# A change to a kernel

A Trainium2 kernel in raw Bass. Each change is traced through the code before it is run; then its result is given, and at the end why.

## The inputs

The reference program's inputs, by name, type and shape:

~~~text
x: float32 [1250, 512]
src: int32 [41250]
dst: int32 [41250]
edge_attr_512: float32 [41250, 512]
L0_gnn_virt_h: float32 [1, 512]
L0_gnn_virt_edge_index: int32 [2, 1]
L0_gnn_Wq: float32 [512, 512]
L0_gnn_Wk: float32 [512, 512]
L0_gnn_Wv: float32 [512, 512]
L0_gnn_bn_gamma: float32 [512]
L0_gnn_bn_beta: float32 [512]
L0_mix_w_qkv: float32 [512, 1536]
L0_mix_w_out: float32 [512, 512]
L0_mix_b_out: float32 [512]
L0_ffn_gate_w: float32 [8, 512]
L0_ffn_w1: float32 [8, 512, 128]
L0_ffn_b1: float32 [8, 128]
L0_ffn_w2: float32 [8, 128, 512]
L0_ffn_b2: float32 [8, 512]
L0_ffn_sw1: float32 [512, 512]
L0_ffn_sb1: float32 [512]
L0_ffn_sw2: float32 [512, 512]
L0_ffn_sb2: float32 [512]
L1_gnn_Wm: float32 [512, 512]
L1_gnn_bm: float32 [512]
L1_gnn_Wu: float32 [512, 1024]
L1_gnn_bu: float32 [512]
L1_gnn_gamma: float32 [512]
L1_gnn_beta: float32 [512]
L1_mix_qkv_w: float32 [1536, 512]
L1_mix_qkv_b: float32 [1536]
L1_mix_out_w: float32 [512, 512]
L1_mix_out_b: float32 [512]
L1_mix_ln_gamma: float32 [512]
L1_mix_ln_beta: float32 [512]
L1_ffn_attn_w: float32 [512, 1]
L1_ffn_attn_b: float32 [1]
L1_ffn_gate_w: float32 [512, 8]
L1_ffn_gate_b: float32 [8]
L1_ffn_w1: float32 [8, 512, 256]
L1_ffn_b1: float32 [8, 256]
L1_ffn_w2: float32 [8, 256, 512]
L1_ffn_b2: float32 [8, 512]
~~~

## The kernel

This version passes the check below. Parts that the changes do not touch are left out, as marked.

~~~python
import concourse.bass as bass
from concourse import mybir
from contextlib import ExitStack
import numpy as np
F32 = mybir.dt.float32
F32R = mybir.dt.float32r
BF16 = mybir.dt.bfloat16
FP16 = mybir.dt.float16
I32 = mybir.dt.int32
U32 = mybir.dt.uint32
U16 = mybir.dt.uint16
ALU = mybir.AluOpType
ACT = mybir.ActivationFunctionType
AX = mybir.AxisListType
ds = bass.ds
N = 1250
D = 512
E = 41250
H = 8
DH = D // H
P = 125
NT = N // P
NP = NT // 2
KT = D // 128
EC = 128
GC = 6
GE = GC * EC
G = -(-E // GE)
STAGE = 2 * D
POOL_LO = (0, 1, 3, 4)
EPS = 1e-5
class Kernel:
    def __init__(self, nc, ctx):
        self.nc, self.ctx = nc, ctx
        self.banks = ctx.enter_context(nc.psum_tensor("banks", [128, 8, 512], F32))
        self.sems = []
    def sem(self, name):
        self.sems.append(self.nc.alloc_semaphore(name=name))
        return self.sems[-1]
    def clear(self):
        self.nc.clear_and_free_semaphores(self.sems)
        self.nc.all_engine_barrier()
        self.sems = []
    def keep(self, name, shape, dt):
        return self.ctx.enter_context(self.nc.sbuf_tensor(name, shape, dt))
def edge_phase(k, src, dst, edge_attr, counts, esum_d, deg, ident, x_in, x, stats):
    nc = k.nc
    ctx = ExitStack()
    with ctx:
        def sb(name, shape, dt):
            return ctx.enter_context(nc.sbuf_tensor(name, shape, dt))
        SW = 418
# ... lines 53 to 94 left out
        def visits(eng, t):
            v0 = eng.value_load(tab[0:1, 0, ds(t, 1)], min_val=0, max_val=NT * G)
            v1 = eng.value_load(tab[0:1, 1, ds(t, 1)], min_val=1, max_val=NT * G)
            return v0, v1
# ... lines 99 to 145 left out
            def rows_of(t):
                act.dma_start(flat(x, t), x_in[ds(t * P, P), :]).then_inc(s_x, 16)
# ... lines 148 to 173 left out
        def _(dve):
# ... lines 175 to 177 left out
            def counts_out(t):
                dve.tensor_copy(counts[:, ds(t, 1), 0:8, :].rearrange("p t (b a) f -> p (t b) (a f)", b=2),
                                banks[:P, 4:6, 0:4 * P])
                dve.tensor_copy(counts[:, ds(t, 1), 8:NT, :].rearrange("p t a f -> p (t a f)"),
                                banks[:P, 6, 0:2 * P]).then_inc(s_tre, 1)
# ... lines 183 to 192 left out
            def link(ins):
                step[0] += 1
                ins.then_inc(s_prep, 1)
                dve.wait_ge(s_prep, step[0])
# ... lines 197 to 221 left out
            with dve.Fori(0, NT) as t:
# ... lines 223 to 237 left out
                stats.tile(dve, t, s_x)
# ... lines 239 to 280 left out
    def __init__(self, k, sb, name, pieces, stages=2):
        self.pieces, self.stages = [], stages
        for dram, hi, lo in pieces:
            rows = min(max(1, STAGE // hi.shape[-1]), hi.shape[1])
            self.pieces += [((dram, r, rows), hi[:, r:r + rows], lo[:, r:r + rows])
                            for r in range(0, hi.shape[1], rows)] if len(hi.shape) == 3 else [((dram, 0, 0), hi, lo)]
        self.stage = sb(f"{name}_stage", [128, stages, STAGE], F32)
        self.s_in = [k.sem(f"s_{name}_w_in{b}") for b in range(stages)]
        self.s_hi = k.sem(f"s_{name}_w_hi")
        self.s_lo = k.sem(f"s_{name}_w_lo")
    def view(self, n):
        hi = self.pieces[n][1]
        rows, size = hi.shape[0], hi.free_size()
        flat = self.stage[:rows, n % self.stages, 0:size]
        return flat if len(hi.shape) == 2 else flat.rearrange("p (a b) -> p a b", b=hi.shape[-1])
    def load(self, sp, *chosen, first=0, last=None):
        for n, ((dram, r, rows), _, _) in list(enumerate(self.pieces))[first:last]:
            if n >= self.stages:
                sp.wait_ge(self.s_lo, n - self.stages + 1)
            if callable(dram):
                dram = dram(*chosen)
            if rows:
                dram = dram[:, r:r + rows]
            sp.dma_start(self.view(n), dram).then_inc(self.s_in[n % self.stages], 16)
    def high(self, act):
        for n, (_, hi, _) in enumerate(self.pieces):
            act.wait_ge(self.s_in[n % self.stages], 16 * (n // self.stages + 1))
            act.copy(hi, self.view(n)).then_inc(self.s_hi, 1)
    def low(self, dve):
        for n, (_, hi, lo) in enumerate(self.pieces):
            dve.wait_ge(self.s_hi, n + 1)
            dve.tensor_tensor(lo, self.view(n), hi.bitcast(F32), ALU.subtract).then_inc(self.s_lo, 1)
    def split(self, pool):
        for n, (_, hi, lo) in enumerate(self.pieces):
            pool.wait_ge(self.s_in[n % self.stages], 16 * (n // self.stages + 1))
            pool.tensor_copy(hi, self.view(n)).then_inc(self.s_hi, 1)
            pool.wait_ge(self.s_hi, n + 1)
            pool.tensor_tensor(lo, self.view(n), hi.bitcast(F32), ALU.subtract).then_inc(self.s_lo, 1)
    def wait(self, pe, pieces=None):
        pe.wait_ge(self.s_lo, pieces or len(self.pieces))
def product(pe, out, lhs, rhs, at, terms, first=True, last=True):
    n = 0
    for term in terms:
        for a, b in ((0, 0), (0, 1), (1, 0)):
            l, r = at(lhs[a], rhs[b], term)
            n += 1
            ins = pe.matmul(out, l, r, start=first and n == 1, stop=last and n == 3 * len(terms))
    return ins
class Normed:
    def __init__(self, k, sb, name, x, mean, rstd, ident, bank, affine=None):
        self.k, self.x, self.mean, self.rstd, self.ident, self.bank = k, x, mean, rstd, ident, bank
        self.affine = affine
        self.xn = sb(f"{name}_xn", [P, 2, D], F32)
        self.hi = sb(f"{name}_hi", [128, KT, 2, P], F32R)
        self.lo = sb(f"{name}_lo", [128, KT, 2, P], F32R)
        self.s_xn = k.sem(f"s_{name}_xn")
        self.s_aff = k.sem(f"s_{name}_aff")
        self.s_xt = k.sem(f"s_{name}_xt")
        self.s_hi = k.sem(f"s_{name}_hi")
        self.s_lo = k.sem(f"s_{name}_lo")
        self.s_used = k.sem(f"s_{name}_used")
    def parts(self):
        return self.hi, self.lo
# ... lines 344 to 358 left out
    def transposes(self, pe, i):
        for h in range(2):
            pe.wait_ge(self.s_xn, 2 * i + h + 1)
            for c in range(KT):
                ins = pe.transpose(self.k.banks[:, self.bank + h, c * P:(c + 1) * P],
                                   self.xn[:, h, c * 128:(c + 1) * 128], self.ident[:P, :P])
            ins.then_inc(self.s_xt, 1)
    def psum(self, h):
        return self.k.banks[:, self.bank + h, 0:KT * P].rearrange("p (c n) -> p c n", n=P)
    def high(self, act, i):
        for h in range(2):
            act.wait_ge(self.s_xt, 2 * i + h + 1)
            act.wait_ge(self.s_used, i + 1)
            act.copy(self.hi[:, :, h, :], self.psum(h)).then_inc(self.s_hi, 1)
    def low(self, dve, i):
        for h in range(2):
            dve.wait_ge(self.s_xt, 2 * i + h + 1)
            dve.wait_ge(self.s_hi, 2 * i + h + 1)
            dve.tensor_tensor(self.lo[:, :, h, :], self.psum(h), self.hi[:, :, h, :].bitcast(F32),
                              ALU.subtract).then_inc(self.s_lo, 1)
    def wait(self, pe, i):
        pe.wait_ge(self.s_lo, 2 * i + 2)
def half_of(h):
    return lambda xt, w, c: (xt[:, c, h, :], w[:, c, :])
def feature_tile(f):
    return lambda w, xt, c: (w[:, c, f * 128:(f + 1) * 128], xt[:, c, :, :].rearrange("p h n -> p (h n)"))
def chain(eng, sem, start=0):
    n = [start]
    def link(ins):
        n[0] += 1
        ins.then_inc(sem, 1)
        eng.wait_ge(sem, n[0])
    return link
class Stats:
    def __init__(self, k, sb, name, x, mean, rstd, again=None):
        self.x, self.mean, self.rstd, self.again = x, mean, rstd, again
        self.stats = sb(f"{name}_stats", [P, NT, k.nc.vector.BN_STATS_DIM], F32)
        self.mv = sb(f"{name}_mv", [P, NT, 2], F32)
        self.var = sb(f"{name}_var", [P, 2, NT], F32)
        self.s_bn = k.sem(f"s_{name}_bn")
        self.s_ag = k.sem(f"s_{name}_ag")
        self.s_st = k.sem(f"s_{name}_st")
        self.s_sq = k.sem(f"s_{name}_sq")
    def tile(self, dve, t, landed=None):
        if landed is not None:
            dve.wait_ge(landed, t * 16 + 16)
        dve.bn_stats(flat(self.stats, t), flat(self.x, t)).then_inc(self.s_bn, 1)
    def tiles(self, dve):
        with dve.Fori(0, NT) as t:
            self.tile(dve, t)
    def finish(self, dve):
        mean, rstd, again, mv, var = self.mean, self.rstd, self.again, self.mv, self.var
        dve.wait_ge(self.s_bn, NT)
        for t in range(NT):
            dve.bn_aggr(mv[:, t, :], self.stats[:, t, :]).then_inc(self.s_ag, 1)
        dve.wait_ge(self.s_ag, NT)
        link = chain(dve, self.s_st)
        link(dve.tensor_copy(mean[:, :], mv[:, :, 0]))
        link(dve.tensor_scalar(var[:, 0, :], mv[:, :, 1], EPS, None, ALU.add))
        dve.wait_ge(self.s_sq, 1)
        link(dve.reciprocal(rstd[:, :], var[:, 1, :]))
        if again is not None:
            link(dve.tensor_tensor(var[:, 0, :], rstd[:, :], rstd[:, :], ALU.mult))
            link(dve.tensor_tensor(var[:, 0, :], var[:, 0, :], mv[:, :, 1], ALU.mult))
            link(dve.tensor_scalar(var[:, 0, :], var[:, 0, :], EPS, None, ALU.add))
            dve.wait_ge(self.s_sq, 2)
            link(dve.reciprocal(again[:, :], var[:, 1, :]))
            link(dve.tensor_tensor(again[:, :], again[:, :], rstd[:, :], ALU.mult))
    def root(self, act):
        act.wait_ge(self.s_st, 2)
        act.activation(self.var[:, 1, :], self.var[:, 0, :], ACT.Sqrt).then_inc(self.s_sq, 1)
        if self.again is not None:
            act.wait_ge(self.s_st, 6)
            act.activation(self.var[:, 1, :], self.var[:, 0, :], ACT.Sqrt).then_inc(self.s_sq, 1)
def attention_phase(k, x, y, mean, rstd, counts, counts_d, ident, Wq, Wk, Wv):
    nc = k.nc
    banks = k.banks
    with ExitStack() as ctx:
        def sb(name, shape, dt):
            return ctx.enter_context(nc.sbuf_tensor(name, shape, dt))
        kst = sb("kst", [128, H, N], F32R)
        vs = sb("vs", [P, NT, H, DH + 1], F32)
        wq = [sb(f"wq_s{a}", [128, KT, D], F32R) for a in range(2)]
        with ExitStack() as inner:
            def sbi(name, shape, dt):
                return inner.enter_context(nc.sbuf_tensor(name, shape, dt))
            wk = [sbi(f"wk_s{a}", [128, KT, D], F32R) for a in range(2)]
            wv = [sbi(f"wv_s{a}", [128, KT, D], F32R) for a in range(2)]
            w = Weights(k, sbi, "akv", [(src.rearrange("(c p) f -> p c f", p=128), t[0][:], t[1][:])
                                        for src, t in ((Wk, wk), (Wv, wv))], stages=3)
            late = Weights(k, sbi, "aq", [(Wq.rearrange("(c p) f -> p c f", p=128), wq[0][:], wq[1][:])])
            xt = Normed(k, sbi, "akv", x, mean, rstd, ident, 0)
            s_stc = k.sem("s_akv_stc")
            s_one = k.sem("s_akv_one")
            s_kp = k.sem("s_akv_kp")
            s_kh = k.sem("s_akv_kh")
            s_kl = k.sem("s_akv_kl")
            s_vp = k.sem("s_akv_vp")
            s_vc = k.sem("s_akv_vc")
            block = inner.enter_context(nc.Block())
            rows = ((0, 64), (64, 128))
            def kcols(i):
                return ds(i * 2 * P, 2 * P)
            @block.sync
            def _(sp):
                w.load(sp)
                late.load(sp)
                sp.dma_start(counts_d.rearrange("t p a d -> p t a d"), counts[:, :, :, :]).then_inc(s_stc, 16)
                sp.wait_ge(s_stc, 16)
            @block.gpsimd
            def _(pool):
                pool.memset(vs[:, :, :, DH:DH + 1], 1.0).then_inc(s_one, 1)
                late.split(pool)
            @block.tensor
            def _(pe):
                pe.sem_inc(xt.s_used, 1)
                xt.transposes(pe, 0)
                w.wait(pe, len(w.pieces) // 2)
                with pe.Fori(0, NP) as i:
                    xt.wait(pe, i)
                    xt.transposes(pe, i + 1)
                    for a in range(4):
                        pe.wait_ge(s_kl, 4 * i + a + 1)
                        product(pe, banks[:, 2 + a % 2, 0:2 * P], wk, xt.parts(), feature_tile(a),
                                range(KT)).then_inc(s_kp, 1)
                    w.wait(pe)
                    for h in range(2):
                        pe.wait_ge(s_vc, 2 * i + h + 1)
                        ins = product(pe, banks[:P, 4 + h, :], xt.parts(), wv, half_of(h), range(KT))
                        ins.then_inc(s_vp, 1)
                    pe.wait_ge(s_vp, 2 * i + 2)
                    pe.sem_inc(xt.s_used, 1)
            @block.scalar
            def _(act):
                act.sem_inc(s_vc, 2)
                xt.high(act, 0)
                w.high(act)
                act.wait_ge(s_one, 1)
                with act.Fori(0, NP) as i:
                    for a in range(4):
                        act.wait_ge(s_kp, 4 * i + a + 1)
                        for e, (r0, r1) in enumerate(rows):
                            ins = act.copy(kst[r0:r1, 2 * a + e, kcols(i)], banks[r0:r1, 2 + a % 2, 0:2 * P])
                        ins.then_inc(s_kh, 1)
                    for h in range(2):
                        act.wait_ge(s_vp, 2 * i + h + 1)
                        act.copy(vs[:, ds(2 * i + h, 1), :, 0:DH].rearrange("p a h d -> p (a h) d"),
                                 banks[:P, 4 + h, :].rearrange("p (h d) -> p h d", d=DH)).then_inc(s_vc, 1)
                    xt.high(act, i + 1)
            @block.vector
            def _(dve):
                dve.sem_inc(s_kl, 2)
                xt.rows(dve, 0)
                xt.low(dve, 0)
                w.low(dve)
                with dve.Fori(0, NP) as i:
                    xt.rows(dve, i + 1)
                    for a in range(4):
                        dve.wait_ge(s_kh, 4 * i + a + 1)
                        for e, (r0, r1) in enumerate(rows):
                            q0, q1 = rows[1 - e]
                            ins = dve.tensor_tensor(kst[q0:q1, 2 * a + e, kcols(i)], banks[r0:r1, 2 + a % 2, 0:2 * P],
                                                    kst[r0:r1, 2 * a + e, kcols(i)].bitcast(F32), ALU.subtract)
                        ins.then_inc(s_kl, 1)
                    xt.low(dve, i + 1)
        UNITS = NT // 2
        SR, ER, PR, AHEAD = 4, 4, 4, 4
        NU = H * UNITS
        QU = 2 * UNITS
        HG = H // 2
        qh = sb("qh", [128, H, 2 * P], F32R)
        ql = sb("ql", [128, H, 2 * P], F32R)
        er = sb("er", [P, ER, 2, 2 * P], F32)
        pr = sb("pr", [P, PR, 2, 2 * P], F32)
        so = sb("so", [DH + 1, 2, 2 * P], F32)
        zr = sb("zr", [P, 2, 2, HG], F32)
        on = sb("on", [P, 2, D // 2], F32)
        xt = Normed(k, sb, "att", x, mean, rstd, ident, 0)
        s_qp = k.sem("s_qp")
        s_qh = k.sem("s_qh")
        s_ql = k.sem("s_ql")
        s_s = k.sem("s_s")
        s_e = k.sem("s_e")
        s_c = k.sem("s_c")
        s_p = k.sem("s_p")
        s_av = k.sem("s_av")
        s_so = k.sem("s_so")
        s_ot = k.sem("s_ot")
        s_on = k.sem("s_on")
        s_n = k.sem("s_n")
        s_y = k.sem("s_y")
        block = ctx.enter_context(nc.Block())
        rows = ((0, 64), (64, 128))
        LO, HI = float(np.exp(np.float32(-5.0))), float(np.exp(np.float32(5.0)))
        @block.tensor
        def _(pe):
            def q_product(i, a):
                pe.wait_ge(s_ql, 4 * i + a + 1)
                product(pe, banks[:, 2, 0:2 * P], wq, xt.parts(), feature_tile(a), range(KT)).then_inc(s_qp, 1)
            def scores(i, n):
                h, u = divmod(n, UNITS)
                if n % QU == 0:
                    pe.wait_ge(s_ql, 4 * i + n // QU + 2)
                pe.wait_ge(s_e, NU * i + n + 1)
                for j in range(2):
                    cols = slice((2 * u + j) * P, (2 * u + j + 1) * P)
                    out = banks[:P, 4 + n % SR, j * 2 * P:(j + 1) * 2 * P]
                    pe.matmul(out, kst[:, h, cols], qh[:, h, :], start=True, stop=False)
                    ins = pe.matmul(out, kst[:, h, cols], ql[:, h, :], start=False, stop=True)
                ins.then_inc(s_s, 1)
            def back(i, h):
                if h == 0:
                    xt.wait(pe, i + 1)
                if h == HG:
                    pe.wait_ge(s_on, 2 * i + 2)
                pe.wait_ge(s_so, H * i + h + 3)
                for g in range(2):
                    ins = pe.transpose(banks[:P, g, h % HG * (DH + 1):(h % HG + 1) * (DH + 1)],
                                       so[:, h % 2, g * P:(g + 1) * P], ident[:DH + 1, :DH + 1])
                ins.then_inc(s_ot, 1)
            pe.sem_inc(xt.s_used, 1)
            pe.sem_inc(s_av, PR)
            xt.transposes(pe, 0)
            xt.wait(pe, 0)
            for a in range(4):
                q_product(0, a)
            pe.wait_ge(s_qp, 4)
            pe.sem_inc(xt.s_used, 1)
            for n in range(AHEAD):
                scores(0, n)
            with pe.Fori(0, NP) as i:
                for n in range(NU):
                    h, u = divmod(n, UNITS)
                    if n + AHEAD < NU:
                        scores(i, n + AHEAD)
                    else:
                        scores(i + 1, n + AHEAD - NU)
                    if n == 3:
                        pe.wait_ge(s_on, 2 * i + 1)
                        xt.transposes(pe, i + 1)
                    pe.wait_ge(s_p, NU * i + n + 1 + ER)
                    if u == 0:
                        pe.wait_ge(s_so, H * i + h + 1)
                        if h % 2 == 0:
                            pe.wait_ge(s_ql, 4 * i + h // 2 + 5)
                    for j in range(2):
                        ins = pe.matmul(banks[:DH + 1, 2 + h % 2, 0:2 * P], vs[:, 2 * u + j, h, :], pr[:, n % PR, j, :],
                                        start=u == 0 and j == 0, stop=u == UNITS - 1 and j == 1)
                    ins.then_inc(s_av, 1)
                    if n % QU == 8:
                        if n < QU:
                            xt.wait(pe, i + 1)
                        pe.wait_ge(s_so, H * i + h + 2)
                        q_product(i + 1, n // QU)
                    if h and u == 2:
                        back(i, h - 1)
                pe.wait_ge(s_qp, 4 * i + 8)
                pe.sem_inc(xt.s_used, 1)
                back(i, H - 1)
        @block.scalar
        def _(act):
            def q_high(i, a):
                act.wait_ge(s_qp, 4 * i + a + 1)
                for e, (r0, r1) in enumerate(rows):
                    for q0, q1 in rows:
                        ins = act.copy(qh[q0:q1, 2 * a + e, :], banks[r0:r1, 2, 0:2 * P])
                ins.then_inc(s_qh, 1)
            def out(i, h):
                act.wait_ge(s_av, NU * i + UNITS * (h + 1) + PR)
                if h >= 2:
                    act.wait_ge(s_ot, H * i + h - 1)
                act.copy(so[:, h % 2, :], banks[:DH + 1, 2 + h % 2, 0:2 * P]).then_inc(s_so, 1)
            act.sem_inc(s_e, SR)
            act.sem_inc(s_so, 2)
            xt.high(act, 0)
            for a in range(4):
                q_high(0, a)
            with act.Fori(0, NP) as i:
                for n in range(NU):
                    h, u = divmod(n, UNITS)
                    act.wait_ge(s_s, NU * i + n + 1)
                    act.wait_ge(s_p, NU * i + n + 1)
                    act.activation(er[:, n % ER, :, :].rearrange("p j n -> p (j n)"),
                                   banks[:P, 4 + n % SR, 0:4 * P], ACT.Exp, scale=1.0 / 8.0).then_inc(s_e, 1)
                    if n == 5:
                        xt.high(act, i + 1)
                    if n % QU == 9:
                        q_high(i + 1, n // QU)
                    if h and u == 2:
                        out(i, h - 1)
                out(i, H - 1)
        @block.vector
        def _(dve):
            def q_low(i, a):
                dve.wait_ge(s_qh, 4 * i + a + 1)
                for e, (r0, r1) in enumerate(rows):
                    for q0, q1 in rows:
                        ins = dve.tensor_tensor(ql[q0:q1, 2 * a + e, :], banks[r0:r1, 2, 0:2 * P],
                                                qh[r0:r1, 2 * a + e, :].bitcast(F32), ALU.subtract)
                ins.then_inc(s_ql, 1)
            def clip(i, n):
                dve.wait_ge(s_e, NU * i + n + 1 + SR)
                dve.tensor_scalar(er[:, n % ER, :, :], er[:, n % ER, :, :], HI, LO, ALU.min, ALU.max).then_inc(s_c, 1)
            def divide(i, q):
                dve.wait_ge(s_ot, H * i + HG * (q + 1))
                out = banks[:P, 0:2, 0:HG * (DH + 1)].rearrange("p g (h d) -> p g h d", d=DH + 1)
                first = 6 * (2 * i + q)
                dve.tensor_scalar(zr[:, 0], out[:, :, :, DH:DH + 1].rearrange("p g h d -> p g (h d)"), 1e-6, None,
                                  ALU.add).then_inc(s_n, 1)
                dve.wait_ge(s_n, first + 1)
                dve.reciprocal(zr[:, 1], zr[:, 0]).then_inc(s_n, 1)
                dve.wait_ge(s_n, first + 2)
                for g in range(2):
                    ins = dve.tensor_tensor(on[:, g, :].rearrange("p (h d) -> p h d", d=DH), out[:, g, :, 0:DH],
                                            zr[:, 1, g, :].unsqueeze(2).to_broadcast([P, HG, DH]), ALU.mult)
                    ins.then_inc(s_n, 1)
                dve.wait_ge(s_n, first + 4)
                dve.sem_inc(s_on, 1)
                dve.wait_ge(s_y, 2 * i + 2)
                for g in range(2):
                    ys = y[:, ds(2 * i + g, 1), q * (D // 2):(q + 1) * (D // 2)].rearrange("p a f -> p (a f)")
                    dve.tensor_tensor(ys, ys, on[:, g, :], ALU.add).then_inc(s_n, 1)
            dve.sem_inc(s_ql, 1)
            dve.sem_inc(s_on, 1)
            dve.sem_inc(s_p, ER)
            xt.rows(dve, 0)
            xt.low(dve, 0)
            for a in range(4):
                q_low(0, a)
            with dve.Fori(0, NP) as i:
                clip(i, 0)
                for n in range(NU):
                    h, u = divmod(n, UNITS)
                    if n + 1 < NU:
                        clip(i, n + 1)
                    dve.wait_ge(s_c, NU * i + n + 1)
                    dve.wait_ge(s_av, NU * i + n + 1)
                    cnt = counts[:, ds(2 * i, 2), 2 * u:2 * u + 2, :].rearrange("p g j d -> p j g d")
                    dve.tensor_tensor(pr[:, n % PR, :, :].rearrange("p j (g d) -> p j g d", g=2),
                                      er[:, n % ER, :, :].rearrange("p j (g d) -> p j g d", g=2), cnt,
                                      ALU.mult).then_inc(s_p, 1)
                    if n == 0:
                        xt.rows(dve, i + 1)
                    if n in (1, 2):
                        t = ds(2 * i + n - 1, 1)
                        dve.tensor_scalar(y[:, t, :].rearrange("p a f -> p (a f)"),
                                          x[:, t, :].rearrange("p a f -> p (a f)"), mean[:, t], rstd[:, t],
                                          ALU.subtract, ALU.mult).then_inc(s_y, 1)
                    if n == 5:
                        xt.low(dve, i + 1)
                    if n % QU == 9:
                        q_low(i + 1, n // QU)
                    if n == UNITS * HG + 2:
                        divide(i, 0)
                divide(i, 1)
                dve.wait_ge(s_n, 6 * (2 * i + 2))
def mix_phase(k, name, x, y, mean, rstd, ident, mask_in, head_cols, head_rows, wqkv, qkv_b, q_cols, wout, out_b, affine=None, base=None,
              norm=None):
    nc, banks = k.nc, k.banks
    with ExitStack() as ctx:
        def sb(nm, shape, dt):
            return ctx.enter_context(nc.sbuf_tensor(f"{name}_{nm}", shape, dt))
        def sem(nm):
            return k.sem(f"s_{name}_{nm}")
        kvw = [sb(f"kvw{a}", [128, KT, D], F32R) for a in range(2)]
        ks8 = [sb(f"ks8{a}", [128, KT, H], F32R) for a in range(2)]
        sel = sb("sel", [H, KT, 128], F32R)
        wq = [sb(f"wq{a}", [128, KT, D], F32R) for a in range(2)]
        bq = sb("bq", [128, KT], F32)
        rows = sb("rows", [P, 5, D], F32)
        s_row = sem("row")
        gb = (rows[:, 3, :], rows[:, 4, :]) if affine else None
        bias = qkv_b is not None
        var = sb("var", [P, D], F32) if norm else None
        with ExitStack() as inner:
            def sbi(nm, shape, dt):
                return inner.enter_context(nc.sbuf_tensor(nm, shape, dt))
            wk = [sbi(f"{name}_wk{a}", [128, KT, D], F32R) for a in range(2)]
            wv = [sbi(f"{name}_wv{a}", [128, KT, D], F32R) for a in range(2)]
            wo = sbi(f"{name}_wo", [128, KT, D], F32)
            wsrc = wqkv.rearrange("(c p) f -> p c f", p=128)
            w = Weights(k, sbi, f"{name}k", [
                (wsrc[:, :, D:2 * D], wk[0][:], wk[1][:]), (wsrc[:, :, 2 * D:3 * D], wv[0][:], wv[1][:])], stages=3)
            late = Weights(k, sbi, f"{name}l", [
                (wsrc[:, :, 0:D], wq[0][:], wq[1][:])], stages=1)
            xt = Normed(k, sbi, f"{name}k", x, mean, rstd, ident, 0, gb)
            kx = sbi(f"{name}_kx", [P, 2, 2, D], F32)
            stats = Stats(k, sbi, f"{name}s", x, base[0], base[1], again=rstd) if base else None
            kf = sbi(f"{name}_kf", [P, 2, D], F32)
            kh, kl, vh, vl = (sbi(f"{name}_{nm}", [P, 2, D], F32R) for nm in ("kh", "kl", "vh", "vl"))
            vf = sbi(f"{name}_vf", [P, 2, D], F32) if bias else None
            kb = sbi(f"{name}_kb", [P, 2, D], F32) if bias else None
            ones = sbi(f"{name}_ones", [P, 2], F32)
            kvm = sbi(f"{name}_kvm", [128, KT, 128], F32)
            ksm = sbi(f"{name}_ksm", [128, KT], F32)
            mask = sbi(f"{name}_mask", [128, 128], F32)
            ones_n = sbi(f"{name}_ones_n", [128, 128], F32) if norm else None
            ks8f = sbi(f"{name}_ks8f", [128, KT, H], F32)
            hcol = sbi(f"{name}_hcol", [128, KT, H], F32)
            hrow = sbi(f"{name}_hrow", [H, KT, 128], F32)
            s_kp, s_vp = sem("kp"), sem("vp")
            s_kb, s_vb = sem("kb"), sem("vb")
            s_ke, s_kf = sem("ke"), sem("kf")
            s_kh, s_kl, s_vh, s_vl = sem("kh"), sem("kl"), sem("vh"), sem("vl")
            s_kv = sem("kv")
            s_one, s_f, s_w, s_wh = sem("one"), sem("f"), sem("w"), sem("wh")
            s_wo = sem("wo")
            if norm:
                centre = sbi(f"{name}_centre", [P, D], F32)
                sq = sbi(f"{name}_sq", [P, 2, D], F32)
                sums_sq = sbi(f"{name}_sums_sq", [P, D], F32)
                s_ba = sem("ba")
                s_bm, s_bc = sem("bm"), sem("bc")
                s_bd, s_bs = sem("bd"), sem("bs")
                s_bv = sem("bv")
            block = inner.enter_context(nc.Block())
            @block.sync
            def _(sp):
                w.load(sp, last=2)
                sp.dma_start(rows[:, 2, :], out_b.partition_broadcast(P)).then_inc(s_row, 16)
                sp.dma_start(hcol[:, :, :], head_cols).then_inc(s_row, 16)
                sp.dma_start(mask[:, :], mask_in).then_inc(s_row, 16)
                if norm:
                    sp.dma_start(ones_n[:, :], norm[0]).then_inc(s_row, 16)
                sp.dma_start(hrow[:, :, :], head_rows).then_inc(s_row, 16)
                if norm:
                    sp.dma_start(rows[:, 0, :], norm[1].partition_broadcast(P)).then_inc(s_row, 16)
                    sp.dma_start(rows[:, 1, :], norm[2].partition_broadcast(P)).then_inc(s_row, 16)
                if affine:
                    sp.dma_start(rows[:, 3, :], affine[0].partition_broadcast(P)).then_inc(s_row, 16)
                    sp.dma_start(rows[:, 4, :], affine[1].partition_broadcast(P)).then_inc(s_row, 16)
                if bias:
                    sp.dma_start(rows[:, 0, :], qkv_b[D:2 * D].partition_broadcast(P)).then_inc(s_row, 16)
                    sp.dma_start(rows[:, 1, :], qkv_b[2 * D:3 * D].partition_broadcast(P)).then_inc(s_row, 16)
                    sp.dma_start(bq[:, :], q_cols).then_inc(s_row, 16)
                w.load(sp, first=2)
                late.load(sp)
                sp.dma_start(wo[:, :, :], wout.rearrange("(c p) f -> p c f", p=128)).then_inc(s_wo, 16)
            nrow = 64 + (48 if norm else 0) + (32 if affine else 0) + (48 if bias else 0)
            @block.gpsimd
            def _(pool):
                pool.memset(ones[:, :], 1.0).then_inc(s_one, 1)
                late.split(pool)
                if norm:
                    pool.sem_inc(s_ba, 1)
                    pool.memset(sums_sq[:, :], 0.0).then_inc(s_ba, 1)
                    with pool.Fori(0, NP) as i:
                        for h in range(2):
                            pool.wait_ge(s_ba, 2 * i + h + 2)
                            pool.wait_ge(s_bs, 2 * i + h + 1)
                            pool.tensor_tensor(sums_sq[:, :], sums_sq[:, :], sq[:, h, :], ALU.add).then_inc(s_ba, 1)
            @block.tensor
            def _(pe):
                pe.sem_inc(xt.s_used, 1)
                pe.sem_inc(s_kv, 2)
                xt.transposes(pe, 0)
                if norm:
                    pe.wait_ge(s_row, nrow)
                    for t in range(NT):
                        ins = pe.matmul(banks[:P, 2, :], ones_n[:P, :P], y[:, t, :], start=t == 0, stop=t == NT - 1)
                    ins.then_inc(s_bm, 1)
                    pe.wait_ge(s_bc, 1)
                w.wait(pe, len(w.pieces) // 2)
                pe.wait_ge(s_one, 2)
                def keys_values(i):
                    xt.wait(pe, i)
                    for h in range(2):
                        if not isinstance(i, int):
                            pe.wait_ge(s_ke, 2 * i + h + 1)
                        product(pe, banks[:P, 2 + h, :], xt.parts(), wk, half_of(h), range(KT)).then_inc(s_kp, 1)
                    w.wait(pe)
                    for h in range(2):
                        if not isinstance(i, int):
                            pe.wait_ge(s_vl, 2 * i + h + 1)
                        ins = product(pe, banks[:P, 4 + h, :], xt.parts(), wv, half_of(h), range(KT))
                        ins.then_inc(s_vp, 1)
                    pe.wait_ge(s_vp, 2 * i + 2)
                    pe.sem_inc(xt.s_used, 1)
                    xt.transposes(pe, i + 1)
                def sums(i):
                    for h in range(2):
                        pe.wait_ge(s_kl, 2 * i + h + 1)
                        pe.wait_ge(s_vl, 2 * i + h + 3)
                        for j in range(KT):
                            c = slice(128 * j, 128 * (j + 1))
                            for a, b in ((vh, kh), (vh, kl), (vl, kh)):
                                pe.matmul(banks[:, 6, c], a[:, h, c], b[:, h, c], start=False, stop=False,
                                          skip_group_check=True)
                            ins = pe.matmul(banks[:, 7, 2 * j:2 * j + 2], kf[:, h, c], ones[:, :], start=False,
                                            stop=False, skip_group_check=True)
                        ins.then_inc(s_kv, 1)
                keys_values(0)
                with pe.Fori(0, NP - 1) as i:
                    keys_values(i + 1)
                    sums(i)
                sums(NP - 1)
                if norm:
                    xt.wait(pe, NP)
                    pe.wait_ge(s_ba, NT + 2)
                    pe.matmul(banks[:P, 1, :], ones_n[:P, :P], sums_sq[:, :], start=True, stop=True).then_inc(s_bv, 1)
                for j in range(KT):
                    if j == 0:
                        pe.wait_ge(s_f, 2)
                        pe.wait_ge(s_wo, 16)
                        late.wait(pe)
                    pe.matmul(banks[:, 2 + j, :], kvm[:, j, :], wo[:, j, :], start=True, stop=True).then_inc(s_w, 1)
            @block.scalar
            def _(act):
                if stats:
                    stats.root(act)
                xt.high(act, 0)
                w.high(act)
                with act.Fori(0, NP) as i:
                    for h in range(2):
                        if bias:
                            act.wait_ge(s_kb, 2 * i + h + 1)
                            src = kb[:, h, :]
                        else:
                            act.wait_ge(s_kp, 2 * i + h + 1)
                            src = banks[:P, 2 + h, :]
                        act.activation(kx[:, h, 0, :], src, ACT.Exp)
                        act.activation(kx[:, h, 1, :], src, ACT.Relu).then_inc(s_ke, 1)
                    xt.high(act, i + 1)
                    for h in range(2):
                        act.wait_ge(s_kf, 2 * i + h + 1)
                        act.copy(kh[:, h, :], kf[:, h, :]).then_inc(s_kh, 1)
                    for h in range(2):
                        if bias:
                            act.wait_ge(s_vb, 2 * i + h + 1)
                        act.wait_ge(s_vp, 2 * i + h + 1)
                        act.wait_ge(s_kv, 2 * i + h + 1)
                        act.copy(vh[:, h, :], vf[:, h, :] if bias else banks[:P, 4 + h, :]).then_inc(s_vh, 1)
                    if norm:
                        for h in range(2):
                            act.wait_ge(s_bd, 2 * i + h + 1)
                            act.wait_ge(s_ba, 2 * i + h + 1)
                            act.activation(sq[:, h, :], flat(y, 2 * i + h), ACT.Square).then_inc(s_bs, 1)
                for j in range(KT):
                    act.wait_ge(s_w, j + 1)
                    act.copy(kvw[0][:, j, :], banks[:, 2 + j, :]).then_inc(s_wh, 1)
            @block.vector
            def _(dve):
                dve.sem_inc(s_ke, 2)
                dve.sem_inc(s_vl, 2)
                if stats:
                    stats.tiles(dve)
                    stats.finish(dve)
                dve.wait_ge(s_row, nrow)
                dve.memset(banks[:, 6:8, :], 0.0).then_inc(s_one, 1)
                xt.rows(dve, 0)
                xt.low(dve, 0)
# ... lines 910 to 983 left out
        def tile(a, t):
            return a[:, ds(t, 1), :].rearrange("p a f -> p (a f)")
        def qbank(f):
            return banks[:, 2 + f // 2, f % 2 * 2 * P:(f % 2 + 1) * 2 * P]
        def zbank(f):
            return banks[:, 4 + f // 2, f % 2 * 2 * P:(f % 2 + 1) * 2 * P]
        @block.tensor
        def _(pe):
            def q_products(i, tiles):
                for f in tiles:
                    product(pe, qbank(f), wq, xt.parts(), feature_tile(f), range(KT)).then_inc(s_qp, 1)
            def taken(i):
                pe.wait_ge(s_qp, KT * (i + 1))
                pe.sem_inc(xt.s_used, 1)
# ... lines 998 to 1027 left out
            def elu(i):
                for f in range(KT):
                    act.wait_ge(s_qp, KT * i + f // 2 * 2 + 2)
                    b = bq[:, f:f + 1] if bias else 0.0
                    act.activation(qx[:, 0, f, :], qbank(f), ACT.Exp, bias=b)
                    act.activation(qx[:, 1, f, :], qbank(f), ACT.Relu, bias=b).then_inc(s_qe, 1)
                for f in range(KT):
                    act.wait_ge(s_qf, KT * i + f + 1)
                    act.copy(qp[0][:, f, :], qf[:, f, :]).then_inc(s_qh, 1)
# ... lines 1037 to 1051 left out
            def elu(i):
                for f in range(KT):
                    dve.wait_ge(s_qe, KT * i + f + 1)
                    dve.scalar_tensor_tensor(qf[:, f, :], qx[:, 0, f, :], 1.0, qx[:, 1, f, :], ALU.min,
                                             ALU.add).then_inc(s_qf, 1)
                for f in range(KT):
                    dve.wait_ge(s_qh, KT * i + f + 1)
                    dve.tensor_tensor(qp[1][:, f, :], qf[:, f, :], qp[0][:, f, :].bitcast(F32),
                                      ALU.subtract).then_inc(s_ql, 1)
# ... lines 1061 to 1130 left out
def eps_of(name):
    return {"mix0": 1e-6, "mix1": 1e-8}[name]
def flat(a, t):
    return a[:, ds(t, 1), :].rearrange("p a f -> p (a f)")
def plain(a, b, c):
    return a[:, c, :], b[:, c, :]
def experts_phase(k, x, mean, rstd, ident, sel, gate_w, w1, sw1, w2, sw2, b1_cols, b2_rows):
    nc, banks = k.nc, k.banks
    EX, FT = 8, 12
    with ExitStack() as ctx:
        def sb(nm, shape, dt):
            return ctx.enter_context(nc.sbuf_tensor(f"moe_{nm}", shape, dt))
        def sem(nm):
            return k.sem(f"s_moe_{nm}")
# ... lines 1145 to 1184 left out
        LINKS = 22
        order = list(range(EX, FT)) + list(range(EX))
        @block.sync
        def _(sp):
            sp.dma_start(b1[:, :], b1_cols).then_inc(s_bl, 16)
            sp.dma_start(hp[0:EX, :, :].rearrange("p a b -> p (a b)"), sel[:, 0:4 * P]).then_inc(s_bl, 16)
            sp.dma_start(hr[0:EX, :, :].rearrange("p a b -> p (a b)"), sel[:, 4 * P:8 * P]).then_inc(s_bl, 16)
            sp.dma_start(g1[0:EX, 0:2, :, :].rearrange("p a b c -> p (a b c)")[:, 0:EX * 128 - 8 * P],
                         sel[:, 8 * P:EX * 128]).then_inc(s_bl, 16)
            w.load(sp)
            late.load(sp)
        @block.gpsimd
        def _(pool):
            pool.iota(iota8[:, :], [[1, EX]], base=0, channel_multiplier=0,
                      allow_small_or_imprecise_dtypes=True).then_inc(s_c0, 1)
            late.split(pool)
# ... lines 1201 to 1270 left out
        def _(dve):
# ... lines 1272 to 1287 left out
            with dve.Fori(0, NP) as i:
                xt.rows(dve, i + 1)
                n = [0]
                def link(ins):
                    n[0] += 1
                    ins.then_inc(s_gs, 1)
                    dve.wait_ge(s_gs, LINKS * i + n[0])
                def wide(a):
                    return a.unsqueeze(2).to_broadcast([P, 2, EX])
# ... lines 1297 to 1326 left out
                for q in range(FT + 1):
                    if q < FT and order[q] < EX:
                        f = order[q]
                        dve.wait_ge(s_r, FT * i + q + 1)
# ... lines 1331 to 1344 left out
def graph_phase(k, x, y, mean, rstd, ident, deg, counts_d, esum_d, wm, wu, bias_rows, gamma, beta):
    nc, banks = k.nc, k.banks
    with ExitStack() as ctx:
        def sb(nm, shape, dt):
            return ctx.enter_context(nc.sbuf_tensor(f"gn_{nm}", shape, dt))
        def sem(nm):
            return k.sem(f"s_gn_{nm}")
# ... lines 1352 to 1391 left out
        def tile_of(eng, n):
            return n % NT if isinstance(n, int) else eng.snap(nc.s_assert_within(n % NT, 0, NT - 1))
        @block.sync
        def _(sp):
            def load(n):
                t = tile_of(sp, n)
                sp.wait_ge(s_cl, n + 1)
                sp.dma_start(cin[:, :, :], counts_d[ds(t, 1), :, :, :].rearrange("t p a d -> (t p) a d")).then_inc(s_in[0], 16)
                sp.wait_ge(s_e1, n + 1)
                sp.dma_start(ein[:, :], esum_d[ds(t, 1), :, :].rearrange("t p f -> (t p) f")).then_inc(s_in[1], 16)
# ... lines 1402 to 1417 left out
        def _(pool):
            late.split(pool)
            pool.wait_ge(s_row, 32)
            with pool.Fori(0, NT) as t:
                pool.tensor_tensor(flat(y, t), flat(y, t), row[:, 1, :], ALU.add).then_inc(s_yb, 1)
        @block.tensor
        def _(pe):
            def sums(n, h):
                pe.wait_ge(s_cl, n + 2)
                pe.wait_ge(s_e1, n + 1)
                for c in range(NT):
                    for m, (a, b) in enumerate(((0, 0), (0, 1), (1, 0))):
                        ins = pe.matmul(banks[:P, 2 + h, :], cs[a][:, c, :], xa[b][:, c, :], start=c == 0 and m == 0,
                                        stop=c == NT - 1 and m == 2)
                ins.then_inc(s_ag, 1)
            pe.sem_inc(xt.s_used, 1)
# ... lines 1434 to 1478 left out
            def counts_high(n):
                act.wait_ge(s_in[0], n * 16 + 16)
                act.wait_ge(s_ag, n + 1)
                act.copy(cs[0][:, :, :], cin[:, :, :]).then_inc(s_ch, 1)
# ... lines 1483 to 1512 left out
            def counts_low(n):
                dve.wait_ge(s_ch, n + 1)
                dve.tensor_tensor(cs[1][:, :, :], cin[:, :, :], cs[0][:, :, :].bitcast(F32),
                                  ALU.subtract).then_inc(s_cl, 1)
            def average(n, h):
                t = tile_of(dve, n)
                dve.wait_ge(s_in[1], n * 16 + 16)
                dve.wait_ge(s_ag, n + 2)
                dve.wait_ge(s_at, n + 1)
                dve.tensor_tensor(ag[:, h, 0:D], banks[:P, 2 + h, :], ein[:, :], ALU.add).then_inc(s_e1, 1)
                dve.tensor_copy(ag[:, h, D:D + 1], rd[:, 2, ds(t, 1)])
                dve.wait_ge(s_e1, n + 2)
                dve.tensor_scalar(ag[:, h, 0:D], ag[:, h, 0:D], rd[:, 1, ds(t, 1)], None, ALU.mult).then_inc(s_e2, 1)
# ... lines 1526 to 1604 left out
def pooled_phase(k, x, mean, rstd, ident, attn_w, attn_b, gate_w, gate_b, w1, b1_cols, w2, b2, out):
    nc, banks = k.nc, k.banks
    EX, HT, TOP = 8, 2, 2
    with ExitStack() as ctx:
        def sb(nm, shape, dt):
            return ctx.enter_context(nc.sbuf_tensor(f"po_{nm}", shape, dt))
        def sem(nm):
            return k.sem(f"s_po_{nm}")
# ... lines 1613 to 1615 left out
        with ExitStack() as inner:
            def sbi(nm, shape, dt):
                return inner.enter_context(nc.sbuf_tensor(f"po_{nm}", shape, dt))
# ... lines 1619 to 1641 left out
            def _(sp):
                sp.dma_start(aw[:, :], attn_w.partition_broadcast(P)).then_inc(s_in, 16)
                sp.dma_start(ab[:, :], attn_b.partition_broadcast(P)).then_inc(s_in, 16)
                sp.dma_start(gw[:, :, :], gate_w.rearrange("(c p) e -> p c e", p=128)).then_inc(s_in, 16)
                sp.dma_start(gb[:, :], gate_b.partition_broadcast(1)).then_inc(s_in, 16)
            @block.gpsimd
            def _(pool):
                pool.memset(ones[:, :], 1.0)
                pool.iota(iota8[:, :], [[1, EX]], base=0, channel_multiplier=0,
                          allow_small_or_imprecise_dtypes=True).then_inc(s_c, 1)
                pool.wait_ge(s_in, 64)
                for t in range(NT):
                    pool.wait_ge(s_x, t + 1)
                    if t >= 2:
                        pool.wait_ge(s_w, t - 1)
                    pool.tensor_tensor(xw[:, t % 2, :], xa[:, t, :], aw[:, :], ALU.mult).then_inc(s_m, 1)
                pool.wait_ge(s_s, 4)
                pool.partition_all_reduce(glob[:, :], top[:, 0:1], 128, bass.bass_isa.ReduceOp.max).then_inc(s_all, 1)
# ... lines 1660 to 1717 left out
            def _(act):
                stats.root(act)
                act.wait_ge(s_s, 5)
                act.activation(sc[:, 1, :], sc[:, 0, :], ACT.Exp, bias=top[:P, 1:2]).then_inc(s_e, 1)
                act.wait_ge(s_s, 10)
                act.activation(r1[:, 2], r1[:, 1], ACT.Exp).then_inc(s_ge, 1)
# ... lines 1724 to 1738 left out
        FT = TOP * HT
# ... lines 1740 to 1744 left out
        def source(a, j, form, **sizes):
            return lambda e: a[ds(e[j], 1)].rearrange(form, **sizes)
# ... lines 1747 to 1769 left out
        def _(sp):
            e = [sp.value_load(chosen[0:1, j:j + 1], min_val=0, max_val=EX - 1) for j in range(TOP)]
            for j in range(TOP):
                sp.dma_start(b1[:, j * HT:(j + 1) * HT], b1_cols[ds(e[j], 1)].rearrange("a p f -> (a p) f"))\
                  .then_inc(s_b1, 16)
            w.load(sp, e)
            with sp.Fori(0, NT) as t:
                sp.wait_ge(s_y, TOP * t + TOP + 2)
                sp.dma_start(out[ds(t * P, P), :], flat(x, t)).then_inc(s_out, 16)
            sp.wait_ge(s_out, NT * 16)
# ... lines 1780 to 1847 left out
def graph_transformer(nc, x_in, src, dst, edge_attr, ident_in, mask_in, head_cols, head_rows, sel_in, mean_in,
# ... lines 1849 to 1853 left out
    counts_d = nc.dram_tensor("edge_counts", [NT, P, NT, P], U16).ap()
    esum_d = nc.dram_tensor("edge_sums", [NT, P, D], F32).ap()
    with ExitStack() as ctx:
# ... lines 1857 to 1863 left out
        with ExitStack() as rows:
            x = rows.enter_context(nc.sbuf_tensor("rows_x", [P, NT, D], F32))
            y = rows.enter_context(nc.sbuf_tensor("rows_y", [P, NT, D], F32))
            with ExitStack() as inner:
                def sb(name, shape, dt):
                    return inner.enter_context(nc.sbuf_tensor(name, shape, dt))
# ... lines 1870 to 1873 left out
                    def _(sp):
                        sp.dma_start(ident[:, :], ident_in).then_inc(s_const, 16)
                        sp.wait_ge(s_const, 16)
# ... lines 1877 to 1889 left out
    def swap(name, *axes):
        return i[name].transpose(*axes) if axes else i[name].T
    def edges(name, pad):
        a = np.pad(i[name], (0, G * GE - E), constant_values=pad)
        return a.reshape(G * GC, EC).T
# ... lines 1895 to 1927 left out
def kernel(**inputs):
    import concourse.bacc as _bacc
    from concourse.bass_utils import run_bass_kernel_spmd as _run
    nc = _bacc.Bacc("TRN2", target_bir_lowering=False, num_devices=1)
    arrays, args = {}, []
    for name, a in lay_out({name: np.asarray(a) for name, a in inputs.items()}).items():
        arrays[f"in_{name}_dram"] = np.ascontiguousarray(a)
        args.append(nc.dram_tensor(f"in_{name}_dram", a.shape, mybir.dt.from_np(a.dtype), kind="ExternalInput").ap())
    args.append(nc.dram_tensor("out_dram", (N, D), F32, kind="ExternalOutput").ap())
    graph_transformer(nc, *args)
    return _run(nc, [arrays], core_ids=[0]).results[0]["out_dram"]
~~~

## The check

Each version is built for the chip and then run in the instruction-level simulator with its race detector on. The run must end, and the outputs must be finite and agree with the reference within bounds. A version can fail by a data race, a semaphore race, a deadlock, NaN or inf, wrong values, a read of memory that it has not written, or a refusal by the build. The simulator fills memory that was never written with NaN and refuses most reads of bytes that still belong to an earlier tile. The race detector takes semaphore waits and drains, with what follows from them, as order. Queue order serves between TensorE's matmuls and transposes, except in the row-tile case below; on another engine it does not order a compute instruction's write after an earlier compute instruction's read, whatever the distance. It also counts as data races, when nothing orders them, two engines on one PSUM bank and 32-partition quadrant, reads included; two matmuls from different row tiles of one tiling mode into one bank and quadrant; and two Pool instructions in which different Q7 cores both read or both write the same 16 partitions, the cores being counted from each operand's start partition. A wait on an engine's compute instruction covers its earlier compute instructions. Most reads of SBUF or PSUM bytes last written under another tensor's name are refused, padding included.

## Change 1, to the kernel above

~~~diff
--- before.py
+++ after.py
@@ -610,7 +610,7 @@
                             xt.wait(pe, i + 1)
                         pe.wait_ge(s_so, H * i + h + 2)
                         q_product(i + 1, n // QU)
-                    if h and u == 2:
+                    if h and u == 3:
                         back(i, h - 1)
                 pe.wait_ge(s_qp, 4 * i + 8)
                 pe.sem_inc(xt.s_used, 1)
~~~

### Trace

1. The only hunk is in PE's `Fori(0, NP)` body of the second attention block: the guard of `back(i, h - 1)` goes from `u == 2` to `u == 3`. It touches the place in PE's queue of reads of `so[:, h % 2]`, transposes into banks 0 and 1, waits on `s_so`, `s_on` and `xt.s_lo`, and the increment of `s_ot`. No shape or operand changes.

2. Constants: NT = 10, UNITS = 5, NU = 40, QU = 10, HG = 4, SR = ER = PR = AHEAD = 4. `back(i, h-1)` for h = 1..7 moves from n = 5h+2 to n = 5h+3: 8, 13, 18, 23, 28, 33, 38. `back(i, 7)` still stands after the loop.

3. First call: does `back(0, 0)` at n = 8 conflict with `q_product(1, 0)`, now in the same trip? The product comes first and waits `s_so >= 0+1+2 = 3`. `back(0, 0)` waits `s_so >= 3` as well. ACT starts `s_so` at 2 and `out(0, 0)` brings it to 3, at ACT's n = 7. `out(0, 0)` needs `s_av >= 5+4 = 9`, which is AV of n = 4 with the initial 4. Both waits are met together. `xt.wait(pe, 1)` is already taken for the product, so this call adds no new dependence.

4. Does a later read of `so` let ACT overwrite it? `out(i, h)` with h >= 2 has `act.wait_ge(s_ot, H * i + h - 1)`. `out(0, 2)` waits for 1, produced by `back(0, 0)` at PE n = 8, while `out(0, 2)` sits at ACT n = 17. The slot is guarded by that wait wherever the call stands.

5. Could ACT and PE block each other there? `out(0, 3)` at ACT n = 22 waits `s_ot >= 2`, from `back(0, 1)` at PE n = 13. That call needs `s_so >= 4` from `out(0, 1)` at ACT n = 12, which needs `s_av >= 14`, AV of n = 9. Each link points backward, so these close.

6. Who else waits on `s_ot`? `divide(i, q)` has `dve.wait_ge(s_ot, H * i + HG * (q + 1))`. `divide(i, 0)` is issued at DVE's `n == UNITS * HG + 2` = 22, after the multiply of n = 22 and before trip 23. For i = 0 it needs `s_ot >= 4`. No `sem_inc` seeds `s_ot`; the printed increments are only those in `back`. So the fourth increment is `back(0, 3)`, now at PE n = 23.

7. What does PE need before reaching that call? In trip 23 it first issues `scores(0, 27)`, waiting `s_e >= 28`: seed 4 plus exp of n = 0..23. Exp 23 at ACT waits `s_s >= 24` and `s_p >= 24`, with `s_p` seeded at 4, so multiply 19 suffices. ACT trip 22 holds `out(0, 3)`, which needs `s_av >= 24`, AV of n = 19, also done. That wait passes.

8. Next in trip 23 comes `pe.wait_ge(s_p, NU * i + n + 1 + ER)`, which is `s_p >= 28`. Seed 4 plus one per multiply means multiplies 0..23 must be complete. After multiply 22 the value is 27. Multiply 23 is issued in DVE trip 23, behind `divide(0, 0)` in DVE's program.

9. Can DVE step past the divide? Its first line is a blocking `dve.wait_ge(s_ot, 4)`, and multiply 23 follows it in the same instruction stream. `clip(i, n + 1)` for 23 is ahead of it but increments only `s_c`. PE waits on multiply 23 before `back(0, 3)`; DVE waits on `back(0, 3)` before multiply 23. At that point `s_ot` = 3 (`back` 0, 1, 2 at n = 8, 13, 18) and `s_p` = 27. The cycle holds on every schedule.

10. Before the edit `back(0, 3)` stood at n = 22, whose wait is `s_p >= 27`, met by multiply 22 just before the divide. The distance was exactly zero trips, so one trip later crosses it.

11. Remaining places: `back(i, 4)` waits `s_on >= 2i+2` from `divide(i, 0)`, later than the stall. `divide(i, 1)` follows DVE's loop, and `back(i, 7)` has no later multiply before it. In banks 0 and 1 the first `back` still follows `xt.wait`, so `high` and `low` have read the transposes first. No race is found ahead of the stall.

12. Weighing: one fault, certain, in pass i = 0 at PE trip 23. PE stays on `s_p >= 28`, DVE on `s_ot >= 4`, and ACT then starves. The forecast is a deadlock, met before any output of this phase is complete.

Verdict before the run: it deadlocks (chance of passing: 2 in 100).

### Result

The version deadlocked.

~~~text
DeadlockException: Deadlock detected!
simulate(): machine quiescent with 15 timeline(s) still parked — deadlock:
  Core 0: DVE waits for PE, PE waits for DVE.
  The program has branches, so an instruction said to be still to come may never run.
  Core 0: DVE is stuck at I-2635 (TensorScalarPtr, kernel.py:666): s_ot (Sem185) is 3 and must be >= 4. PE I-1537 (Matmult, kernel.py:576) adds 1 on each pass of its loop, and PE is stuck in that loop at I-1724; 7 more instructions would add to it.
  Core 0: PE is stuck at I-1724 (Matmult, kernel.py:605): s_p (Sem182) is 27 and must be >= 28. DVE I-2343 (TensorTensor, kernel.py:697) adds 1 on each pass of its loop, and DVE is stuck in that loop at I-2635; 39 more instructions would add to it.
  Core 0: ACT is stuck at I-2192 (Activation, kernel.py:641): s_p (Sem182) is 27 and must be >= 28. DVE I-2343 (TensorTensor, kernel.py:697) adds 1 on each pass of its loop, and DVE is stuck in that loop at I-2635; 39 more instructions would add to it.
  Core 0: SP is stuck at I-2834 (EventSemaphore): barrier_Pool_Activation_PE_DVE_SP_release (Sem97) is 0 and must be >= 
~~~

## Trying a fix

Step 9 found this fault: DVE's line has `s_ot` at 3 of 4, PE's line `s_p` at 27 of 28, both in pass 0. Keeping `u == 3` needs multiply 23 issued before `divide(i, 0)`, so the divide must follow one trip later.

~~~diff
--- before.py
+++ after.py
@@ -709,5 +709,5 @@
                     if n % QU == 9:
                         q_low(i + 1, n // QU)
-                    if n == UNITS * HG + 2:
+                    if n == UNITS * HG + 3:
                         divide(i, 0)
                 divide(i, 1)
~~~

With the divide at n = 23, multiply 23 lifts `s_p` to 28 first, so PE reaches `back(0, 3)` and `s_ot` reaches 4. The new risk is the next user of banks 0 and 1: `back(i, 4)` at n = 28 waits `s_on >= 2i + 2`, which the divide supplies five trips earlier. `so` stays guarded by `s_ot`, and the order of the `s_n` counts is unchanged. No second cycle shows. Chance of passing: 95 in 100.

The patched version passed the check.

The passing run confirms that the cycle is gone and that neither a second stall nor a race follows; the patched version was not run on a chip. The patch cures the fault and keeps `u == 3`. It moves `divide(i, 0)` one trip later, which leaves it five trips ahead of `back(i, 4)`, as in the kernel before the change; between `back(i, 3)` and the divide there is again no trip to spare. "Keeping `u == 3` needs multiply 23 issued before `divide(i, 0)`" is too strong: `back` placed ahead of PE's `s_p` wait in trip 23 would also break the cycle.

## Why change 1 failed

The rule comes from the code: a blocking wait holds back everything later in its engine's stream, so what another engine must pass before it signals may not stand behind the wait for that signal. Before the change, the fourth `back` stood in PE trip 22, whose wait needed only multiply 22, which DVE issues ahead of the divide. A chip would hang too (not run): the hang page of the Trainium skill names an unsatisfiable set of semaphore waits as a cause of hangs.

The trace in hindsight. The forecast was right, and by the real cause. Steps 6 to 9 decided it, and the message confirms both predicted shortfalls. Step 10 rightly found that the former position had no trip to spare.

Recounted, the waits of steps 3 to 5 and 7 hold: `s_av` 9, 14 and 24, `s_ot` 1 and 2, `s_s` 24. The count of `s_ot` in the message shows that the three earlier `back` calls ran. The stalled run could not settle whether a race lies later in the pass, which step 11 left at the part ahead of the stall; the patched version keeps every moved `back` and passed with the race detector on.

To carry over. When a call that signals another engine moves to a later trip of a software pipeline, compare the waits PE must pass before it in the new trip with what the waiting engine can still issue before its own blocking wait; here one trip later needed a multiply queued behind `divide`.
